# A change to a kernel

A Trainium2 kernel in raw Bass. Each change is traced through the code before it is run; then its result is given, and at the end why.

## The inputs

From the reference program:

~~~python
kernel_name = 'mk_sandwich_d1_jaxref_r4_190b6e'
_drawn_inputs = setup_inputs
def setup_inputs(seed: int=0):
    np.random.seed(seed)
    _w = jnp.asarray
    def _L0_attn_setup():
        import jax, jax.numpy as jnp
        import numpy as np
        H = 16
        def rotate_half(x):
            x1 = x[..., ::2]
            x2 = x[..., 1::2]
            return jnp.concatenate((-x2, x1), axis=-1)
        def rope_cache(n, hd):
            freqs = 10000.0 ** (-jnp.arange(0, hd, 2, dtype=jnp.float32) / hd)
            angles = jnp.arange(n, dtype=jnp.float32)[:, None] * freqs
            sin = jnp.sin(angles)
            cos = jnp.cos(angles)
            sin = jnp.stack([sin, sin], axis=-1).reshape(n, hd)
            cos = jnp.stack([cos, cos], axis=-1).reshape(n, hd)
            return (sin, cos)
        key = jax.random.key(seed)
        k1, k2, k3 = jax.random.split(key, 3)
        dim, inner = (256, 256)
        x = jax.random.normal(k1, (2, 512, dim), dtype=jnp.float32)
        w_qkv = jax.random.normal(k2, (dim, 3 * inner), dtype=jnp.float32) * dim ** (-0.5)
        w_out = jax.random.normal(k3, (inner, dim), dtype=jnp.float32) * inner ** (-0.5)
        b_out = jnp.zeros((dim,), dtype=jnp.float32)
        return {'x': x, 'w_qkv': w_qkv, 'w_out': w_out, 'b_out': b_out}
    _L0_attn_in = _L0_attn_setup()
    def _L0_ffn_setup():
        import jax, jax.numpy as jnp
        import numpy as np
        TOP_K = 2
        key = jax.random.key(seed)
        ks = jax.random.split(key, 7)
        B, L, D, H, E, S = (2, 512, 256, 128, 16, 512)
        s = lambda fan_in: (1.0 / np.sqrt(fan_in)).astype(np.float32)
        return {'x': jax.random.normal(ks[0], (B, L, D), jnp.float32), 'gate_w': jax.random.normal(ks[1], (E, D), jnp.float32) * s(D), 'w1': jax.random.normal(ks[2], (E, H, D), jnp.float32) * s(D), 'w2': jax.random.normal(ks[3], (E, D, H), jnp.float32) * s(H), 'sfc1': jax.random.normal(ks[4], (S, D), jnp.float32) * s(D), 'sfc2': jax.random.normal(ks[5], (S, D), jnp.float32) * s(D), 'sfc3': jax.random.normal(ks[6], (D, S), jnp.float32) * s(S)}
    _L0_ffn_in = _L0_ffn_setup()
    _d = {'L0_attn_x': _L0_attn_in['x'], 'L0_attn_w_qkv': _L0_attn_in['w_qkv'], 'L0_attn_w_out': _L0_attn_in['w_out'], 'L0_attn_b_out': _L0_attn_in['b_out'], 'L0_ffn_gate_w': _L0_ffn_in['gate_w'], 'L0_ffn_w1': _L0_ffn_in['w1'], 'L0_ffn_w2': _L0_ffn_in['w2'], 'L0_ffn_sfc1': _L0_ffn_in['sfc1'], 'L0_ffn_sfc2': _L0_ffn_in['sfc2'], 'L0_ffn_sfc3': _L0_ffn_in['sfc3']}
    _x0 = _d['L0_attn_x']
    _d['L0_attn_x'] = jax.random.normal(jax.random.fold_in(jax.random.key(seed), 1), (8, 512, 256), dtype=_x0.dtype)
    del _x0
    return _d
def setup_inputs(seed=0):
    import zlib
    import numpy as np
    out = dict(_drawn_inputs(seed))
    spreads = {'L0_attn_b_out': (0.0, 0.1)}
    factors = {}
    for name, (base, spread) in spreads.items():
        noise = np.random.default_rng([zlib.crc32(name.encode()), seed]).standard_normal(out[name].shape)
        drawn = base * np.exp(spread * noise) if base else spread * noise
        out[name] = jnp.asarray(drawn.astype(out[name].dtype))
    for name, factor in factors.items():
        out[name] = (out[name] * factor).astype(out[name].dtype)
    return out
~~~

## The kernel

This version passes the check below. Parts that the changes do not touch are left out, as marked.

~~~python
import concourse.bass as bass
from concourse import mybir
from contextlib import ExitStack
B, N, D, H, HD = 8, 512, 256, 16, 16
P = 128
QT = N // P
DC = D // P
GH = 4
NG = H // GH
EPS = 1e-5
F32 = mybir.dt.float32
F32R = mybir.dt.float32r
# ... lines 13 to 17 left out
def attention(nc, ctx, x_in, w_qkv, cos_in, sin_in, ident_in, rows_in, X, O, ident, ident_r):
    def sb(name, shape, dt=F32):
        return ctx.enter_context(nc.sbuf_tensor(name, shape, dt))
    def ps(name, shape):
        return ctx.enter_context(nc.psum_tensor(name, shape, F32))
    def sem(name):
        return ctx.enter_context(nc.semaphore(name))
# ... lines 25 to 42 left out
    qk = [sb(f"qk{i}", [P, QT, 2 * D]) for i in range(2)]
    v_aug = [sb(f"v_aug{i}", [P, QT, H, 2 * HD]) for i in range(2)]
    turned_hi = [sb(f"turned_hi{k}", [P, N], F32R) for k in "qk"]
    turned_lo = [sb(f"turned_lo{k}", [P, N], F32R) for k in "qk"]
# ... lines 47 to 51 left out
    turned = nc.dram_tensor("turned", (2, 2, 2, P, N), F32, kind="Internal").ap()
    negmax = [sb(f"negmax{i}", [P, QT, GH]) for i in range(2)]
    parts = sb("parts", [P, QT * GH, 2])
    part_r = sb("part_r", [P, QT * GH], F32R)
    max_rows = sb("max_rows", [2 * GH, N], F32R)
    o_t = sb("o_t", [P, N])
    rden = sb("rden", [P, QT * GH])
    score = ps("score", [P, 2, N])
    ring = [ps(f"ring{i}", [P, 2, N]) for i in range(2)]
# ... lines 61 to 68 stand in the diff
        sem(x) for x in "var_done rstd_done xn_done xt_ps xth_done xtl_done".split())
    qk_ps, qk_out, v_ps, v_done, rope_part, rope_part_v, rope_sum, qk_done = (
        sem(x) for x in "qk_ps qk_out v_ps v_done rope_part rope_part_v rope_sum qk_done".split())
    turn_ps, high_done, low_done, nat_ps, max_done, nm_hi, nm_done = (
        sem(x) for x in "turn_ps high_done low_done nat_ps max_done nm_hi nm_done".split())
    mt_ps, mt_done, sc_ps, exp_done, av_ps, ot_done, nt_ps, rden_done, on_done = (
        sem(x) for x in "mt_ps mt_done sc_ps exp_done av_ps ot_done nt_ps rden_done on_done".split())
    stored, placed = ([sem(f"{x}{k}") for k in "qk"] for x in ("stored", "placed"))
    max_placed = [sem(f"max_placed{i}") for i in range(2)]
    x_v = x_in.rearrange("b (t p) d -> p (b t) d", p=P)
    w_v = w_qkv.rearrange("(c p) n -> p c n", p=P)
    NGT = B * NG
    FILLS = 20
    LEAD = 14
    ROUNDS = [(G, r) for G in range(-5, NGT) for r in range(8)]
    TAIL = [(NGT, r) for r in range(4)]
    def natural_at(G, r):
        n = G * 8 + r + LEAD
        return (n // 8, n // 4 % 2, n % 4) if 0 <= n < NGT * 8 else None
    def av_at(G, r):
        if r % 2:
# ... lines 90 to 105 stand in the diff
        if (G, r) in FIRST:
            return FIRST[G, r]
        if r == 5:
# ... lines 109 to 120 stand in the diff
        return Gn * 8 + p * 4 + t
    def rope_products(engine, t, a, b, done):
        heads = lambda x: x.rearrange("p (h d) -> p h d", d=HD)
        src = heads(qk_raw[t % 2][:, :])
        c = cos[:, t, :].unsqueeze(1).broadcast_to([P, 2 * H, HD])
        engine.tensor_tensor(heads(a), src, c, ALU.mult).then_inc(done, 1)
        for half in range(2):
            cols = slice(8 * half, 8 * half + 8)
            engine.tensor_tensor(heads(b)[:, :, cols], src[:, :, 1 - half::2],
                                 sin[:, t, cols].unsqueeze(1).broadcast_to([P, 2 * H, 8]), ALU.mult).then_inc(done, 1)
    def wait_placed(engine, J, kind):
        engine.wait_ge(placed[kind], 16 * 6 * (J + 1))
    def operands(G, p):
# ... lines 134 to 148 stand in the diff
                sp.wait_ge(done, J * 2 + kind + 1)
                sp.dma_start(turned[J % 2, kind, part], src[kind][:, :].bitcast(F32)).then_inc(stored[kind], 16)
        def place(J, kind):
            sp.wait_ge(stored[kind], 32 * (J + 1))
            if J >= 3:
                sp.wait_ge(sc_ps, (J - 3) * 32 + 32)
            st = (q_st, k_st)[kind][J % 3]
            for off, part in ((0, 0), (16, 1 - kind), (32, kind)):
                heads = turned[J % 2, kind, part].rearrange("(h a d) n -> a d h n", a=2, d=HD)
                for a in range(2):
                    sp.dma_start(st[64 * a + off:64 * a + off + HD, :, :].bitcast(F32), heads[a]).then_inc(placed[kind], 16)
# ... lines 160 to 167 left out
        for i in range(3):
            for st, rows in ((q_st, zero_rows), (k_st, one_rows)):
                for a in range(2):
                    sp.dma_start(st[i][64 * a + 48:64 * a + 64, :, :].bitcast(F32),
                                 rows[:, :].unsqueeze(1).broadcast_to([HD, 4, N])).then_inc(rows_set, 16)
        sp.wait_ge(rows_set, 16 * 12)
# ... lines 174 to 203 stand in the diff
    def gpsimd_engine(pool):
        nc.gpsimd.memset(halves[:, :], -0.5)
        nc.gpsimd.memset(zero[:, :], 0.0).then_inc(zero_done, 1)
        nc.gpsimd.memset(zero_rows[:, :], 0.0)
        nc.gpsimd.memset(one_rows[:, :], 1.0).then_inc(consts, 1)
        for i in range(2):
            last = nc.gpsimd.memset(v_aug[i][:, :, :, :], 1.0)
        last.then_inc(ones_v, 1)
        pool.wait_ge(ones_v, 1)
        def row_scale(b):
            pool.wait_ge(var_done, b + 1)
# ... lines 215 to 221 stand in the diff
                pool.wait_ge(qk_done, n)
            if b > 1 and t == 0:
                pool.wait_ge(turn_ps, (b - 1) * QT)
# ... lines 225 to 230 stand in the diff
            maxima = negmax[Gn % 2][:, :, :].rearrange("p t i -> p (t i)")
            pool.wait_ge(max_done, Gn * 8 + 8)
            if Gn > 0:
                pool.wait_ge(mt_ps, Gn)
            nc.gpsimd.tensor_copy(part_r[:, :], maxima).then_inc(nm_hi, 1)
            pool.wait_ge(nm_hi, Gn + 1)
            nc.gpsimd.tensor_copy(parts[:, :, 0], part_r[:, :].bitcast(F32)).then_inc(nm_done, 1)
            nc.gpsimd.tensor_tensor(parts[:, :, 1], maxima, part_r[:, :].bitcast(F32), ALU.subtract).then_inc(nm_done, 1)
# ... lines 239 to 262 stand in the diff
                act.wait_ge(xt_ps, b * DC + n + 1)
                if b > 0 and n == 0:
                    act.wait_ge(v_ps, b * 2)
                nc.scalar.copy(xt_hi[:, n, :], bank[:, :]).then_inc(xth_done, 1)
            if what == "qk":
                act.wait_ge(qk_ps, b * QT + n + 1)
                if b * QT + n > 1:
                    act.wait_ge(qk_done, b * QT + n - 1)
                nc.scalar.copy(qk_raw[n % 2][:, :], bank[:, :]).then_inc(qk_out, 1)
            if what == "v":
                act.wait_ge(v_ps, b * 2 + n + 1)
                if b > 1 and n == 0:
# ... lines 275 to 286 stand in the diff
                    act.wait_ge(max_placed[(Gm - 1) % 2], 64 * ((Gm - 1) // 2 + 1))
                nc.scalar.copy(max_rows[:, :], misc[0:2 * GH, :]).then_inc(mt_done, 1)
            elif what != "n":
                a_job(Gm, what, p)
        def out_job(G):
            act.wait_ge(av_ps, G * QT + QT)
            if G > 0:
                act.wait_ge(nt_ps, G)
            nc.scalar.copy(o_t[:, :], av[:, :]).then_inc(ot_done, 1)
        act.wait_ge(tables, 48)
        nc.scalar.copy(ident_r[:, :], ident[:, :]).then_inc(w_hi_done, 1)
        act.wait_ge(w_loaded, 16)
# ... lines 299 to 305 stand in the diff
                before = G * QT + r // 2 - 1
                if before > 0:
                    act.wait_ge(av_ps, before)
                for a in range(2):
                    act.wait_ge(sc_ps, R * 2 + a + 1)
                    nc.scalar.activation(probs[r // 2 % 2][r % 2][:, a, :], score[:, a, :], ACT.Exp,
# ... lines 312 to 316 left out
        out_job(NGT - 1)
    def vector_engine(dve):
        def norm_stats(b, t):
            dve.sem_inc(held, 1)
            nc.vector.bn_stats(stats[:, t, :], X[:, b * QT + t, :]).then_inc(stats_done, 1)
# ... lines 322 to 328 left out
        def norm_apply(b, t):
            if t == 0:
                dve.wait_ge(rstd_done, b + 1)
                if b > 0:
                    dve.wait_ge(qk_done, b * QT)
                if b > 0:
                    dve.wait_ge(xt_ps, b * DC)
            nc.vector.tensor_scalar(xn[:, t, :], X[:, b * QT + t, :], meanvar[:, t, 0:1], rstd[:, t:t + 1],
                                    ALU.subtract, ALU.mult).then_inc(xn_done, 1)
        def xt_low(b, c, bank=misc):
# ... lines 339 to 347 stand in the diff
            if t == 0 and p == 0 and Gn > 1:
                dve.wait_ge(nm_done, (Gn - 1) * 2)
            nc.vector.tensor_reduce(negmax[Gn % 2][:, t, 2 * p:2 * p + 2], ring[t % 2][:, :, :], AX.X, ALU.max,
                                    negate=True).then_inc(max_done, 1)
        def normalise(Gn):
            b, g = Gn // NG, Gn % NG
            dve.wait_ge(nt_ps, Gn + 1)
            if Gn > 0:
                dve.wait_ge(on_done, Gn)
            view = misc[:, :].rearrange("p (t i) -> p t i", i=2 * HD)
            nc.vector.reciprocal(rden[:, :], view[:, :, HD]).then_inc(rden_done, 1)
            dve.wait_ge(rden_done, Gn + 1)
            nc.vector.tensor_tensor(
                O[:, b * QT:(b + 1) * QT, g * GH * HD:(g + 1) * GH * HD].rearrange("p t (i j) -> p t i j", i=GH),
                view[:, :, 0:HD].rearrange("p (t i) j -> p t i j", t=QT),
                rden[:, :].rearrange("p (t i) -> p t i", t=QT).unsqueeze(3).broadcast_to([P, QT, GH, HD]),
                ALU.mult).then_inc(on_done, 1)
        dve.wait_ge(x_first, 16)
        for t in range(QT):
            norm_stats(0, t)
        norm_aggregate(0)
        dve.wait_ge(w_hi_done, 2)
        nc.vector.tensor_tensor(w_lo[:, :, :], w_raw[:, :, :], w_hi[:, :, :].bitcast(F32),
                                ALU.subtract).then_inc(w_split, 1)
        for t in range(QT):
# ... lines 373 to 379 stand in the diff
        dve.wait_ge(tables, 48)
        for t in (1, 3):
            dve.wait_ge(qk_out, t + 1)
            pa, pb = (probs[1][0][:, i, :] for i in range(2))
            rope_products(nc.vector, t, pa, pb, rope_part_v)
            dve.wait_ge(rope_part_v, (t // 2 + 1) * 3)
            nc.vector.tensor_tensor(qk[0][:, t, :], pa, pb, ALU.add).then_inc(rope_sum, 1)
# ... lines 387 to 392 stand in the diff
                before = "n", NGT - 1, 0
            if before and before[0] == "xt":
# ... lines 395 to 412 stand in the diff
        def a_job(b, what, n, bank=misc):
            if what == "xt":
                if n == 0:
                    pe.wait_ge(xn_done, b * QT + QT)
                for t in range(QT):
                    last = nc.tensor.transpose(bank[:, t * P:(t + 1) * P], xn[:, t, n * P:(n + 1) * P], ident[:, :])
                last.then_inc(xt_ps, 1)
                return
            if what == "qk":
                if n == 0:
                    pe.wait_ge(xtl_done, b * DC + DC)
                tiles, cols, width = [n], slice(0, 2 * D), 2 * D
            else:
                tiles, cols, width = [2 * n, 2 * n + 1], slice(2 * D, 3 * D), D
            terms = [(k, t, c, x, w) for k, t in enumerate(tiles) for c in range(DC)
                     for x, w in ((xt_lo, w_hi), (xt_hi, w_lo), (xt_hi, w_hi))]
            for j, (k, t, c, x, w) in enumerate(terms):
                last = nc.tensor.matmul(bank[:, k * width:(k + 1) * width], x[:, c, t * P:(t + 1) * P], w[:, c, cols],
                                        start=j == 0, stop=j == len(terms) - 1, skip_group_check=True)
# ... lines 432 to 438 stand in the diff
                pe.wait_ge(low_done, Gm * 2 + n + 1)
            elif what == "m":
                pe.wait_ge(mt_done, Gm + 1)
            elif what == "n":
                pe.wait_ge(on_done, Gm + 1)
            elif what == "xt":
                pe.wait_ge(xtl_done, Gm * DC + n + 1)
            elif what == "qk":
# ... lines 447 to 462 stand in the diff
                    last = nc.tensor.transpose(misc[0:2 * GH, t * P:(t + 1) * P],
                                               parts[:, t * GH:t * GH + GH, :].rearrange("p i c -> p (i c)"), ident[:, :])
                last.then_inc(mt_ps, 1)
            elif what == "n":
                pe.wait_ge(ot_done, Gm + 1)
                for t in range(QT):
                    last = nc.tensor.transpose(misc[:, t * P:(t + 1) * P], o_t[:, t * P:(t + 1) * P], ident[:, :])
                last.then_inc(nt_ps, 1)
            else:
                a_job(Gm, what, p)
        def natural_scores(Gn, p, t):
            if t == 0:
                for kind in range(2):
                    wait_placed(pe, Gn // 2, kind)
# ... lines 477 to 479 left out
            half = ring[t % 2]
            for a in range(2):
                rows = slice(64 * a, 64 * a + 48)
                last = nc.tensor.matmul(half[:, a, :], q[rows, t * P:(t + 1) * P], k[rows, :],
# ... lines 484 to 491 left out
            q, k = operands(G, p)
            rows = slice(64 * a, 64 * a + 64)
            nc.tensor.matmul(score[:, a, :], k[rows, kt * P:(kt + 1) * P], q[rows, :], start=True, stop=True).then_inc(sc_ps, 1)
        def attend(G, kt):
            b, g = G // NG, G % NG
# ... lines 497 to 502 stand in the diff
                last = nc.tensor.matmul(av[32 * i:32 * i + 32, :], v_aug[b % 2][:, kt, g * GH + i, :],
                                        probs[kt % 2][i // 2][:, i % 2, :], start=kt == 0, stop=kt == QT - 1)
            last.then_inc(av_ps, 1)
        pe.wait_ge(w_hi_done, 2)
        pe.wait_ge(xn_done, QT)
        read_out = {"xt": xtl_done, "qk": qk_out, "v": v_done}
        for job, (what, n) in enumerate(A_JOBS):
            if job == DC:
                pe.wait_ge(w_split, 1)
                pe.wait_ge(xtl_done, DC)
            elif job > DC:
# ... lines 514 to 520 stand in the diff
            if natural_at(G, r):
                natural_scores(*natural_at(G, r))
            if 0 <= G < NGT:
                scores(G, r % 2, r // 2, 1)
            if av_at(G, r):
                attend(*av_at(G, r))
            if misc_at(G, r):
                misc_job(misc_at(G, r))
        attend(NGT - 1, QT - 1)
        misc_job(("n", NGT - 1, 0))
    return sync_engine, gpsimd_engine, scalar_engine, vector_engine, tensor_engine
NT = B * QT
E, HID = 16, 128
# ... lines 534 to 546 left out
def for_rows(engine, row):
    row(0)
    with engine.Fori(1, B) as b:
# ... lines 550 to 564 left out
def feed_forward(nc, ctx, w_out, b_out, gate_t, experts_t, iota_in, upper_in, steps_in, rows128_in, rows_in, rows_out, out, X, O, ident):
    def sb(name, shape, dt=F32):
        return ctx.enter_context(nc.sbuf_tensor(name, shape, dt))
    def sem(name):
        return ctx.enter_context(nc.semaphore(name))
# ... lines 570 to 573 left out
    CHUNK = ALL // B
# ... lines 575 to 601 left out
    def in_row(b):
        return not isinstance(b, int) or 0 <= b < B
    def row_steps(engine, step):
        for s in range(4):
            step(s)
        with engine.Fori(4, B - 1) as s:
            step(s)
        for s in range(B - 1, B + 3):
            step(s)
    with ExitStack() as sub:
        psem = lambda name: sub.enter_context(nc.semaphore("p_" + name))
        sbt = lambda name, shape, dt=F32: sub.enter_context(nc.sbuf_tensor("p_" + name, shape, dt))
        bank = lambda name, shape: sub.enter_context(nc.psum_tensor("p_" + name, shape, F32))
        small_in, small_hi, small_lo = (psem(x) for x in "small_in small_hi small_lo".split())
        raw_in, raw_hi, raw_lo = ([psem(f"{x}{h}") for h in range(2)] for x in ("raw_in", "raw_hi", "raw_lo"))
        flat_s, ta_s, ha_s, la_s, proj_s, bn1_s, ag1_s, var1_s, pow1_s, nmr1_s = (
            psem(x) for x in "flat ta ha la proj bn1 ag1 var1 pow1 nmr1".split())
        z_s, x1_s, bn2_s, ag2_s, var2_s, pow2_s, nmr2_s = (psem(x) for x in "z x1 bn2 ag2 var2 pow2 nmr2".split())
        x2_s, tc_s, keep_s, hc_s, lc_s, gate_s, lt_s, lg_s, chain_s, gap_s, ratio_s, route_s = (
            psem(x) for x in "x2 tc keep hc lc gate lt lg chain gap ratio route".split())
# ... lines 622 to 643 left out
        bank_a = [bank(f"a{c}", [P, N]) for c in range(DC)]
        bank_y = [bank(f"y{c}", [P, 2, D]) for c in range(2)]
        bank_c = [bank(f"c{c}", [P, N]) for c in range(DC)]
        bank_g = bank("g", [P, N])
        bank_l = bank("l", [P, QT, E])
# ... lines 649 to 687 left out
        def scalar(act):
            def split(s, h):
                act.wait_ge(raw_in[h], (s + 1) * 16)
                nc.scalar.copy(portion(s, h, 0), raw[h][:, :].rearrange("p (a r) -> p a r", r=P)).then_inc(raw_hi[h], 1)
            def copy_heads(b):
                if later(b):
                    act.wait_ge(ta_s, b * DC)
                nc.scalar.copy(heads[:, :, :], tiles_of(O, b)).then_inc(flat_s, 1)
            def step(s):
                if in_row(s):
                    for c in range(DC):
# ... lines 699 to 701 left out
                        nc.scalar.copy(ta_hi[:, c, :], bank_a[c][:, :]).then_inc(ha_s, 1)
                b = s - 2
                if in_row(b):
# ... lines 705 to 708 left out
                    for t in range(QT):
                        nc.scalar.activation(x2[:, t, :], one(X, b * QT + t), ACT.Identity,
                                             bias=nmr[1][:, t:t + 1], scale=rstd[1][:, t:t + 1]).then_inc(x2_s, 1)
                b = s - 3
                if in_row(b):
# ... lines 714 to 716 left out
                    nc.scalar.copy(lt[:, :], bank_g[0:E, :]).then_inc(lt_s, 1)
# ... lines 718 to 724 left out
                if in_row(b):
                    for c in range(DC):
# ... lines 727 to 729 left out
                        nc.scalar.copy(tc_hi[:, c, :], bank_c[c][:, :]).then_inc(hc_s, 1)
# ... lines 731 to 735 left out
                if in_row(s):
                    split(s, 0)
                    split(s, 1)
            act.wait_ge(small_in, 80)
            nc.scalar.copy(small_h[:, :], small_raw[:, :]).then_inc(small_hi, 1)
            copy_heads(0)
            row_steps(act, step)
        def vector(dve):
# ... lines 744 to 759 left out
            def step(s):
# ... lines 761 to 779 left out
                if in_row(b):
                    dve.wait_ge(z_s, b * QT + QT)
                    nc.vector.tensor_tensor(tiles_of(X, b), tiles_of(X, b), tiles_of(O, b), ALU.add).then_inc(x1_s, 1)
# ... lines 783 to 788 left out
                if in_row(b):
                    dve.wait_ge(x1_s, b + 1)
                    statistics(1, b, lambda t: one(X, b * QT + t), bn2_s, ag2_s, var2_s)
# ... lines 792 to 814 left out
        def tensor(pe):
            def transposes(banks, src, sem):
                for c in range(DC):
                    for t in range(QT):
                        last = nc.tensor.transpose(banks[c][:, t * P:(t + 1) * P], src[:, t, c * P:(c + 1) * P], ident[:, :])
                    last.then_inc(sem, 1)
# ... lines 821 to 825 left out
            def step(s):
# ... lines 827 to 832 left out
                if in_row(s - 3):
# ... lines 834 to 837 left out
                    for t in range(QT):
                        last = nc.tensor.transpose(bank_l[:, t, :], lt[:, t * P:(t + 1) * P], ident[0:E, 0:E])
                    last.then_inc(lg_s, 1)
                if in_row(s):
                    pe.wait_ge(la_s, s * DC + DC)
                    for k in range(2):
                        if later(s):
                            pe.wait_ge(z_s, s * QT - 2 + 2 * k)
                        for t in (2 * k, 2 * k + 1):
                            cols = slice(t * P, (t + 1) * P)
                            for bias_part in (small_l, small_h):
                                nc.tensor.matmul(bank_y[k][:, t % 2, :], first_row[:, :], bias_part[:, BIAS:BIAS + D],
                                                 start=t % 2 == 0 and bias_part is small_l, stop=False, skip_group_check=True)
# ... lines 851 to 866 left out
    HALF = B // 2
# ... lines 868 to 872 left out
    def shared_expert(stack, name, b0, moved_s, counted_s):
        (flat_s, tr_s, hi_s, lo_s, a_s, g_s, silu_s, h_s, hh_s, hl_s, y_s, out_s) = (
            stack.enter_context(nc.semaphore(f"{name}_{x}")) for x in "flat tr hi lo a g silu h hh hl y out".split())
# ... lines 876 to 882 left out
        class Steps:
            banks, out = bank_y, out_s
            def copy_row(act, r):
                if later(r):
                    act.wait_ge(tr_s, r * DC)
                nc.scalar.copy(flat[:, :, :], tiles_of(O, b0 + r)).then_inc(flat_s, 1)
            def high(act, r):
                for c in range(DC):
# ... lines 891 to 893 left out
                    nc.scalar.copy(t_hi[:, c, :], bank_t[c][:, :]).then_inc(hi_s, 1)
            def silus(act, r, n):
# ... lines 896 to 903 left out
                nc.scalar.copy(h_hi[n % 2][:, :], silu[n % 2][:, :]).then_inc(hh_s, 1)
            def keep(act, r):
# ... lines 906 to 908 left out
                for k in range(2):
                    nc.scalar.copy(O[:, bass.ds((b0 + r) * QT + 2 * k, 2), :].rearrange("p t d -> p (t d)"), bank_y[k][:, :]).then_inc(out_s, 1)
# ... lines 911 to 922 left out
            def transposes(pe, r):
# ... lines 924 to 926 left out
                for c in range(DC):
                    for t in range(QT):
                        last = nc.tensor.transpose(bank_t[c][:, t * P:(t + 1) * P], flat[:, t, c * P:(c + 1) * P], ident[:, :])
# ... lines 930 to 963 left out
    with ExitStack() as sub:
        psem = lambda name: sub.enter_context(nc.semaphore(name))
        sbt = lambda name, shape, dt=F32: sub.enter_context(nc.sbuf_tensor(name, shape, dt))
        in_s, hot_s, const_s, pe_s, chain_s, place_s, moved_s, row_s = (psem("s_" + x) for x in "in hot const pe chain place moved row".split())
# ... lines 968 to 978 left out
        place = sbt("place", [P, NT, E])
# ... lines 980 to 990 left out
        def scalar(act):
# ... lines 992 to 1000 left out
            nc.scalar.copy(upper_r[:, :], upper[:, :]).then_inc(const_s, 1)
# ... lines 1002 to 1013 left out
        def vector(dve):
# ... lines 1015 to 1030 left out
            chain.step(nc.vector.tensor_reduce(end[0][:, :], wide, AX.X, ALU.add))
# ... lines 1032 to 1039 left out
            chain.step(nc.vector.tensor_reduce(owner[:, :], passed[:, :, :], AX.X, ALU.add))
# ... lines 1041 to 1045 left out
            chain.step(nc.vector.tensor_tensor(place[:, :, :], bank_in, base[:, :].unsqueeze(1).broadcast_to([P, NT, E]), ALU.add))
            chain.step(nc.vector.tensor_tensor(place[:, 1:NT, :], place[:, 1:NT, :], run[src][:, 0:NT - 1, :], ALU.add))
            for k in range(2):
                chain.step(nc.vector.tensor_tensor(chosen[k][:, :, :], hot[k][:, :, :], place[:, :, :], ALU.mult))
            for k in range(2):
                chain.step(nc.vector.tensor_reduce(slots[:, :, k], chosen[k][:, :, :], AX.X, ALU.add))
# ... lines 1052 to 1058 left out
        def gpsimd(pool):
            pool.wait_ge(place_s, 1)
            for b in range(B):
# ... lines 1062 to 1065 left out
                if b < HALF or b == B - 1:
# ... lines 1067 to 1069 left out
    with ExitStack() as sub:
        psem = lambda name: sub.enter_context(nc.semaphore(name))
        sbt = lambda name, shape, dt=F32: sub.enter_context(nc.sbuf_tensor(name, shape, dt))
        (xt_s, xhi_s, xlo_s, h_s, pre_s, silu_s, gt_s, ghi_s, glo_s, y_s, yb_s) = (
            psem("m_" + x) for x in "xt xhi xlo h pre silu gt ghi glo y yb".split())
# ... lines 1075 to 1084 left out
        bank = lambda name: [sub.enter_context(nc.psum_tensor(f"m_{name}{i}", [P, D], F32)) for i in range(2)]
        bank_x, bank_h, bank_g, bank_y = bank("bx"), bank("bh"), bank("bg"), bank("by")
# ... lines 1087 to 1108 left out
        def gpsimd(pool):
            def store(four, half):
                pool.wait_ge(yb_s, four * 4 + 4)
                pool.dma_start(out_v[bass.ds(four, 1)].rearrange("a p f d -> p (a f) d"), y[half][:, :, :]).then_inc(store_s[half], 16)
            with pool.Fori(0, TILES // 8) as eight:
                for half in range(2):
                    store(eight * 2 + half, half)
            for half in range(2):
                pool.wait_ge(store_s[half], 16 * (TILES // 8))
        def scalar(act):
            def step(s, i, eight):
# ... lines 1120 to 1124 left out
                if valid(s):
# ... lines 1126 to 1128 left out
                    nc.scalar.copy(x_hi[i % 2][:, :], bank_x[i % 2][:, :]).then_inc(xhi_s, 1)
                if valid(s - 4):
                    j = (i - 4) % 8
                    before = eight if j < 4 else eight - 1
                    act.wait_ge(y_s, s - 3)
                    if j % 4 == 0 and later(before):
                        act.wait_ge(store_s[j // 4], before * 16)
                    nc.scalar.copy(y[j // 4][:, j % 4, :], bank_y[j % 2][:, :]).then_inc(yb_s, 1)
                if valid(s - 2):
# ... lines 1138 to 1140 left out
                    nc.scalar.copy(g_hi[i % 2][:, :], bank_g[i % 2][:, 0:P]).then_inc(ghi_s, 1)
            for_tiles(act, step, 4)
        def vector(dve):
            def step(s, i, eight):
# ... lines 1145 to 1147 left out
                if valid(s - 1):
# ... lines 1149 to 1152 left out
                    nc.vector.tensor_reduce(pre[q][:, :], bank_h[q][:, :].rearrange("p (k r) -> p r k", k=2), AX.X, ALU.add).then_inc(pre_s, 1)
# ... lines 1154 to 1157 left out
        def tensor(pe):
            at_r = [pe.alloc_register(name=f"expert_at{j}") for j in range(8)]
            def step(s, i, eight):
# ... lines 1161 to 1163 left out
                if valid(s):
# ... lines 1165 to 1167 left out
                    for c in range(DC):
                        last = nc.tensor.transpose(bank_x[i % 2][:, c * P:(c + 1) * P], rows[i // 2][:, i % 2, c * P:(c + 1) * P], ident[:, :])
# ... lines 1170 to 1182 left out
                if valid(s - 2):
# ... lines 1184 to 1186 left out
                    nc.tensor.transpose(bank_g[i % 2][:, 0:P], g[i % 2][:, :], ident[:, :]).then_inc(gt_s, 1)
# ... lines 1188 to 1198 left out
    with ExitStack() as sub:
        psem = lambda name: sub.enter_context(nc.semaphore("e_" + name))
        sbt = lambda name, shape, dt=F32: sub.enter_context(nc.sbuf_tensor("e_" + name, shape, dt))
        (sum0_s, sum_s, bn_s, ag_s, var_s, pow_s, nmr_s, z_s, res_s, out_s, held) = (
            psem(x) for x in "sum0 sum bn ag var pow nmr z res out held".split())
# ... lines 1204 to 1212 left out
        def sync(sp):
            def row(b):
                sp.wait_ge(res_s, b + 1)
                sp.dma_start(out_v[:, bass.ds(b * QT, QT), :], tiles_of(X, b)).then_inc(out_s, 16)
            for_rows(sp, row)
            sp.wait_ge(out_s, 16 * B)
        def gpsimd(pool):
# ... lines 1220 to 1224 left out
            for b in range(B):
# ... lines 1226 to 1233 left out
            scale_row(B - 1)
        def scalar(act):
            def normalise(b):
                act.wait_ge(nmr_s, b + 1)
                for t in range(QT):
                    nc.scalar.activation(one(O, b * QT + t), one(O, b * QT + t), ACT.Identity,
                                         bias=nmr[:, t:t + 1], scale=rstd[:, t:t + 1]).then_inc(z_s, 1)
            def pair(j, has_next):
# ... lines 1242 to 1247 left out
                if later(j):
                    normalise(j * 2 - 2)
# ... lines 1250 to 1253 left out
                if later(j):
                    normalise(j * 2 - 1)
# ... lines 1256 to 1259 left out
            normalise(B - 2)
            normalise(B - 1)
# ... lines 1262 to 1264 left out
        def vector(dve):
# ... lines 1266 to 1292 left out
            def residual(b):
                dve.wait_ge(z_s, b * QT + QT)
                nc.vector.tensor_tensor(tiles_of(X, b), tiles_of(X, b), tiles_of(O, b), ALU.add).then_inc(res_s, 1)
# ... lines 1296 to 1329 left out
            scale_of_mean(B - 2)
# ... lines 1331 to 1334 left out
            variances(B - 1)
            residual(B - 2)
            scale_of_mean(B - 1)
            residual(B - 1)
        run_block(nc, sync=sync, gpsimd=gpsimd, scalar=scalar, vector=vector, tensor=tensor)
def transformer_layer(nc, x, w_qkv, w_out, b_out, gate_t, experts_t, cos, sin, ident_in, iota,
                      upper, steps, rows128, rows_in, rows_out, out):
    with ExitStack() as ctx:
        X = ctx.enter_context(nc.sbuf_tensor("X", [P, NT, D], F32))
        O = ctx.enter_context(nc.sbuf_tensor("O", [P, NT, D], F32))
        ident = ctx.enter_context(nc.sbuf_tensor("identity", [P, P], F32))
        ident_r = ctx.enter_context(nc.sbuf_tensor("identity_r", [P, P], F32R))
        with ExitStack() as sub:
            sync, gpsimd, scalar, vector, tensor = attention(nc, sub, x, w_qkv, cos, sin, ident_in, rows_in,
                                                               X, O, ident, ident_r)
            run_block(nc, sync, gpsimd, scalar, vector, tensor)
        with ExitStack() as sub:
            feed_forward(nc, sub, w_out, b_out, gate_t, experts_t, iota, upper, steps,
                         rows128, rows_in, rows_out, out, X, O, ident)
def kernel(L0_attn_x, L0_attn_w_qkv, L0_attn_w_out, L0_attn_b_out, L0_ffn_gate_w, L0_ffn_w1, L0_ffn_w2,
# ... lines 1355 to 1388 left out
    aps = {k: nc.dram_tensor("in_" + k, a.shape, mybir.dt.from_np(a.dtype), kind="ExternalInput").ap()
           for k, a in inputs.items()}
    out = nc.dram_tensor("out", (B, N, D), F32, kind="ExternalOutput").ap()
    rows_in, rows_out = (nc.dram_tensor(name, (TILES * P, D), F32, kind="Internal").ap() for name in ("rows_in", "rows_out"))
# ... lines 1393 to 1395 left out
~~~

## The check

Each version is built for the chip and then run in the instruction-level simulator with its race detector on. The run must end, and the outputs must be finite and agree with the reference within bounds. A version can fail by a data race, a semaphore race, a deadlock, NaN or inf, wrong values, a read of memory that it has not written, or a refusal by the build. The simulator fills memory that was never written with NaN and refuses most reads of bytes that still belong to an earlier tile. The race detector takes semaphore waits and drains, with what follows from them, as order. Queue order serves between TensorE's matmuls and transposes, except in the row-tile case below; on another engine it does not order a compute instruction's write after an earlier compute instruction's read, whatever the distance. It also counts as data races, when nothing orders them, two engines on one PSUM bank and 32-partition quadrant, reads included; two matmuls from different row tiles of one tiling mode into one bank and quadrant; and two Pool instructions in which different Q7 cores both read or both write the same 16 partitions, the cores being counted from each operand's start partition. A wait on an engine's compute instruction covers its earlier compute instructions. Most reads of SBUF or PSUM bytes last written under another tensor's name are refused, padding included.

## Change 1, to the kernel above

~~~diff
--- before.py
+++ after.py
@@ -61,8 +61,8 @@
     av = ps("av", [P, N])
     misc = ps("misc", [P, N])
     held = sem("held")
-    zero_done, filled, x_first, x_rest, w_loaded, tables = (
-        sem(x) for x in "zero_done filled x_first x_rest w_loaded tables".split())
+    zero_done, filled, x_first, x_second, x_rest, w_loaded, tables = (
+        sem(x) for x in "zero_done filled x_first x_second x_rest w_loaded tables".split())
     w_hi_done, w_split, consts, rows_set, ones_v, stats_done, aggr_done = (
         sem(x) for x in "w_hi_done w_split consts rows_set ones_v stats_done aggr_done".split())
     var_done, rstd_done, xn_done, xt_ps, xth_done, xtl_done = (
@@ -90,16 +90,11 @@
             return None
         Ga, kt = (G, r // 2 - 1) if r else (G - 1, QT - 1)
         return (Ga, kt) if 0 <= Ga < NGT else None
-    A_JOBS = [("xt", 0), ("xt", 1), ("qk", 0), ("qk", 1), ("qk", 2), ("v", 0), ("qk", 3), ("v", 1)]
-    FIRST = {(-5, 1): ("turn", 0, 0), (-5, 4): ("turn", 0, 1), (-5, 6): ("turn", 1, 0), (-4, 0): ("turn", 1, 1),
-             (-2, 2): ("xt", 1, 0), (-2, 4): ("xt", 1, 1), (-2, 6): ("qk", 1, 0), (-1, 0): ("qk", 1, 1),
-             (-1, 4): ("qk", 1, 2), (-1, 6): ("qk", 1, 3), (0, 5): ("turn", 2, 0), (0, 7): ("turn", 2, 1),
-             (1, 0): ("turn", 3, 0), (1, 2): ("turn", 3, 1), (0, 4): None, (0, 6): None, (1, 1): ("xt", 2, 0), (1, 4): ("xt", 2, 1),
-             (1, 6): ("qk", 2, 0), (2, 0): ("qk", 2, 1), (2, 2): ("qk", 2, 2), (2, 4): ("qk", 2, 3), (3, 1): None,
-             (3, 2): ("turn", 4, 0)}
-    STEADY = {(0, 0): ("turn", 1), (0, 1): ("v", 0), (0, 2): ("v", 1), (0, 4): ("xt", 0), (0, 6): ("xt", 1),
-              (1, 1): ("qk", 0), (1, 6): ("qk", 1), (2, 0): ("qk", 2), (2, 4): ("qk", 3),
-              (3, 1): ("turn", 0), (3, 4): ("turn", 0), (3, 6): ("turn", 1)}
+    A_JOBS = [("xt", 0), ("xt", 1), ("qk", 0), ("qk", 1), ("qk", 2), ("v", 0), ("qk", 3), ("v", 1), ("turn", 0), ("turn", 1)]
+    FIRST = {(-2, 5): ("turn", 1, 0), (-1, 0): ("turn", 1, 1)}
+    STEADY = {(0, 0): ("v", 4, 0), (0, 1): ("turn", 4, 1), (0, 2): ("v", 4, 1), (0, 4): ("xt", 8, 0), (0, 7): ("xt", 8, 1),
+              (1, 1): ("turn", 3, 2), (1, 7): ("turn", 3, 3), (2, 1): ("qk", 6, 0), (2, 4): ("qk", 6, 1), (2, 7): ("qk", 6, 2),
+              (3, 1): ("qk", 5, 3), (3, 7): ("turn", 5, 0)}
     def misc_at(G, r):
         if r == 3:
             return ("m", G + 1, 0) if 0 <= G + 1 < NGT else None
@@ -109,12 +104,11 @@
             return ("n", G - 1, 0) if G > 0 else None
         if (G % NG, r) not in STEADY:
             return None
-        what, n = STEADY[G % NG, r]
-        if what == "turn":
-            b = (G + 5) // NG
-            return (what, 2 * b + n, int((G % NG, r) in ((0, 0), (3, 4)))) if 2 <= b < B else None
-        b = {"v": G + 4, "xt": G + 8, "qk": G // NG * NG + 8}[what] // NG
-        return (what, b, n) if (1 if what == "v" else 2) <= b < B else None
+        what, ahead, n = STEADY[G % NG, r]
+        b = (G + ahead) // NG
+        if not 1 <= b < B:
+            return None
+        return (what, 2 * b + n // 2, n % 2) if what == "turn" else (what, b, n)
     MISC = [(G, r, misc_at(G, r)) for G, r in ROUNDS if misc_at(G, r)] + [(NGT, 1, ("n", NGT - 1, 0))]
     MISC_BEFORE = {now[2]: before[2] for before, now in zip(MISC, MISC[1:])}
     def number(Gn, p, t):
@@ -134,15 +128,14 @@
         return (st[G // 2 % 3][:, G % 2 * 2 + p, :] for st in (q_st, k_st))
     def norm_at(G):
         b = (G + 9) // NG
-        return 2 if G == 0 else b if G % NG == 3 and 3 <= b < B else None
+        return b if G % NG == 3 and 2 <= b < B else None
     def sync_engine(sp):
         sp.dma_start(X[:, 0:QT, :], x_v[:, 0:QT, :]).then_inc(x_first, 16)
         sp.dma_start(w_raw[:, :, :], w_v).then_inc(w_loaded, 16)
         sp.dma_start(ident[:, :], ident_in).then_inc(tables, 16)
         sp.dma_start(cos[:, :, :], cos_in.rearrange("(t p) d -> p t d", p=P)).then_inc(tables, 16)
         sp.dma_start(sin[:, :, :], sin_in.rearrange("(t p) d -> p t d", p=P)).then_inc(tables, 16)
-        for b in range(1, B):
-            sp.dma_start(X[:, b * QT:(b + 1) * QT, :], x_v[:, b * QT:(b + 1) * QT, :]).then_inc(x_rest, 16)
+        sp.dma_start(X[:, QT:2 * QT, :], x_v[:, QT:2 * QT, :]).then_inc(x_second, 16)
         fill = rows_in.rearrange("(n s p) d -> n p s d", n=FILLS, p=P)
         def store(J, kind):
             for part, (src, done) in enumerate(((turned_hi, high_done), (turned_lo, low_done))):
@@ -174,30 +167,25 @@
         for J in range(2):
             for kind in range(2):
                 store(J, kind)
+            for kind in range(2):
                 place(J, kind)
+            if J == 0:
+                for b in range(2, B):
+                    sp.dma_start(X[:, b * QT:(b + 1) * QT, :], x_v[:, b * QT:(b + 1) * QT, :]).then_inc(x_rest, 16)
         for G in range(-1, NGT):
-            J = G // 2 + 2
-            if G == 0:
-                store(2, 0)
-            if G == 1:
-                store(2, 1)
-                place(2, 0)
-                place(2, 1)
-                store(3, 0)
-                store(3, 1)
-            if G % NG == 3 and 3 < (G + 5) // 2 < NGT // 2:
-                store((G + 5) // 2, 0)
-                store((G + 5) // 2, 1)
-            loading = G > 0 and G % 2 == 0 and J < NGT // 2
-            if loading:
-                place(J, 0)
-            if G % NG == 0 and G > 0 and J + 1 < NGT // 2:
-                store(J + 1, 0)
-                store(J + 1, 1)
+            turn, b = G % NG, (G + NG) // NG
+            if turn < 2 and 1 <= b < B:
+                store(2 * b + turn, 0)
+                store(2 * b + turn, 1)
+            if turn == 2 and 1 <= b < B:
+                place(2 * b + 1, 0)
             if 0 <= G + 1 < NGT:
                 place_maxima(G + 1)
-            if loading:
-                place(J, 1)
+            if turn == 2 and 1 <= b < B:
+                place(2 * b + 1, 1)
+            if turn == 0 and 1 <= b < B:
+                place(2 * b, 0)
+                place(2 * b, 1)
             if 0 <= G < FILLS:
                 sp.dma_start(fill[G], zero[:, :].unsqueeze(1).broadcast_to([P, fill.shape[2], D])).then_inc(filled, 16)
         sp.wait_ge(filled, 16 * FILLS)
@@ -215,7 +203,7 @@
             if b > 0:
                 pool.wait_ge(xn_done, b * QT)
             nc.gpsimd.tensor_tensor(rstd[:, :], vareps[:, :], halves[:, :], ALU.pow).then_inc(rstd_done, 1)
-        def rope(b, t, elsewhere=2):
+        def rotated(b, t):
             n = b * QT + t
             pool.wait_ge(qk_out, n + 1)
             if n > 0:
@@ -225,6 +213,8 @@
             if t == 0 and b > 0:
                 pool.wait_ge(xt_ps, (b + 1) * DC)
             rope_products(nc.gpsimd, t, rope_a, rope_b, rope_part)
+        def rope_add(b, t, elsewhere=2):
+            n = b * QT + t
             pool.wait_ge(rope_part, (n - elsewhere) * 3 + 3)
             nc.gpsimd.tensor_tensor(qk[b % 2][:, t, :], rope_a, rope_b, ALU.add).then_inc(qk_done, 1)
         def max_split(Gn):
@@ -239,24 +229,25 @@
         pool.wait_ge(tables, 48)
         row_scale(0)
         for t in (0, 2):
-            rope(0, t, t // 2)
+            rotated(0, t)
+            rope_add(0, t, t // 2)
         row_scale(1)
-        for G in range(-1, NGT):
-            if G == -1:
-                rope(1, 0)
-                rope(1, 1)
-            if G + 1 < NGT:
+        for G in range(-2, NGT):
+            b = (G + 6) // NG
+            if G % NG == 3 and b < B:
+                rotated(b, 2)
+            if 0 <= G + 1 < NGT:
                 max_split(G + 1)
+            if G % NG == 2 and b < B:
+                for t in range(2):
+                    rotated(b, t)
+                    rope_add(b, t)
+            if G % NG == 3 and b < B:
+                rope_add(b, 2)
+                rotated(b, 3)
+                rope_add(b, 3)
             if norm_at(G) is not None:
                 row_scale(norm_at(G))
-            if G == -1:
-                rope(1, 2)
-                rope(1, 3)
-            b = G // NG + 2
-            if G > 0 and G % NG in (1, 2) and b < B:
-                for t in range(QT):
-                    if (t >= (1 if b == 2 else 2)) == (G % NG == 2):
-                        rope(b, t)
     def scalar_engine(act):
         def a_job(b, what, n, bank=misc):
             if what == "xt":
@@ -275,12 +266,14 @@
                     act.wait_ge(av_ps, (b - 1) * NG * QT)
                 nc.scalar.copy(v_aug[b % 2][:, 2 * n:2 * n + 2, :, 0:HD].rearrange("p t h d -> p (t h) d"),
                                bank[:, :].rearrange("p (h d) -> p h d", d=HD)).then_inc(v_done, 1)
+        def turned_high(J, kind, bank=misc):
+            act.wait_ge(turn_ps, J * 2 + kind + 1)
+            if J > 0:
+                act.wait_ge(stored[kind], 32 * J)
+            nc.scalar.copy(turned_hi[kind][:, :], bank[:, :]).then_inc(high_done, 1)
         def misc_job(what, Gm, p):
             if what == "turn":
-                act.wait_ge(turn_ps, Gm * 2 + p + 1)
-                if Gm > 0:
-                    act.wait_ge(stored[p], 32 * Gm)
-                nc.scalar.copy(turned_hi[p][:, :], misc[:, :]).then_inc(high_done, 1)
+                turned_high(Gm, p)
             elif what == "m":
                 act.wait_ge(mt_ps, Gm + 1)
                 if Gm > 0:
@@ -299,7 +292,10 @@
         nc.scalar.copy(w_hi[:, :, :], w_raw[:, :, :]).then_inc(w_hi_done, 1)
         act.wait_ge(ones_v, 1)
         for job, (what, n) in enumerate(A_JOBS):
-            a_job(0, what, n, (misc, av)[job % 2])
+            if what == "turn":
+                turned_high(0, n, (misc, av)[job % 2])
+            else:
+                a_job(0, what, n, (misc, av)[job % 2])
         for G, r in ROUNDS:
             if G >= 0:
                 R = G * 8 + r
@@ -339,9 +335,9 @@
             dve.wait_ge(xth_done, b * DC + c + 1)
             nc.vector.tensor_tensor(xt_lo[:, c, :], bank[:, :], xt_hi[:, c, :].bitcast(F32),
                                     ALU.subtract).then_inc(xtl_done, 1)
-        def turned_low(J, kind):
+        def turned_low(J, kind, bank=misc):
             dve.wait_ge(high_done, J * 2 + kind + 1)
-            nc.vector.tensor_tensor(turned_lo[kind][:, :], misc[:, :], turned_hi[kind][:, :].bitcast(F32),
+            nc.vector.tensor_tensor(turned_lo[kind][:, :], bank[:, :], turned_hi[kind][:, :].bitcast(F32),
                                     ALU.subtract).then_inc(low_done, 1)
         def row_max(Gn, p, t):
             dve.wait_ge(nat_ps, number(Gn, p, t) + 1)
@@ -373,7 +369,7 @@
             norm_apply(0, t)
         for c in range(DC):
             xt_low(0, c, (misc, av)[c])
-        dve.wait_ge(x_rest, 16 * (B - 1))
+        dve.wait_ge(x_second, 16)
         for t in range(QT):
             norm_stats(1, t)
         norm_aggregate(1)
@@ -387,6 +383,10 @@
             dve.wait_ge(rope_sum, t // 2 + 1)
             dve.wait_ge(qk_done, t)
             dve.sem_inc(qk_done, 1)
+        for kind in range(2):
+            turned_low(0, kind, (misc, av)[kind])
+        for t in range(QT):
+            norm_apply(1, t)
         for G, r in ROUNDS + TAIL:
             before = misc_at(G, r - 1) if r else misc_at(G - 1, 7)
             if (G, r) == (NGT, 2):
@@ -395,18 +395,17 @@
                 xt_low(*before[1:])
             if before and before[0] == "turn":
                 turned_low(*before[1:])
+            if before and before[0] == "n":
+                normalise(before[1])
             if natural_at(G, r):
                 row_max(*natural_at(G, r))
-            if before and before[0] == "n":
-                normalise(before[1])
-            if (G, r) == (-4, 1):
-                for t in range(QT):
-                    norm_apply(1, t)
+            if norm_at(G) == 2 and r == 0:
+                dve.wait_ge(x_rest, 16 * (B - 2))
             if norm_at(G) is not None and r < 4:
                 norm_stats(norm_at(G), r)
             if norm_at(G) is not None and r == 4:
                 norm_aggregate(norm_at(G))
-            if norm_at(G) is not None and r == 6:
+            if norm_at(G) is not None and r == 7:
                 for t in range(QT):
                     norm_apply(norm_at(G), t)
     def tensor_engine(pe):
@@ -432,7 +431,7 @@
             last.then_inc(qk_ps if what == "qk" else v_ps, 1)
         def misc_free(job):
             if job not in MISC_BEFORE:
-                pe.wait_ge(qk_out, QT)
+                pe.wait_ge(low_done, 1)
                 return
             what, Gm, n = MISC_BEFORE[job]
             if what == "turn":
@@ -447,16 +446,18 @@
                 pe.wait_ge(qk_out, Gm * QT + n + 1)
             else:
                 pe.wait_ge(v_done, Gm * 2 + n + 1)
+        def turn_job(J, kind, bank=misc):
+            b, half = J // 2, J % 2
+            pe.wait_ge(qk_done, b * QT + QT)
+            for t in range(QT):
+                last = nc.tensor.transpose(bank[:, t * P:(t + 1) * P], qk[b % 2][:, t, (2 * kind + half) * P:(2 * kind + half + 1) * P],
+                                           ident[:, :])
+            last.then_inc(turn_ps, 1)
         def misc_job(job):
             what, Gm, p = job
             misc_free(job)
             if what == "turn":
-                b, half = Gm // 2, Gm % 2
-                pe.wait_ge(qk_done, b * QT + QT)
-                for t in range(QT):
-                    last = nc.tensor.transpose(misc[:, t * P:(t + 1) * P], qk[b % 2][:, t, (2 * p + half) * P:(2 * p + half + 1) * P],
-                                               ident[:, :])
-                last.then_inc(turn_ps, 1)
+                turn_job(Gm, p)
             elif what == "m":
                 pe.wait_ge(nm_done, Gm * 2 + 2)
                 for t in range(QT):
@@ -497,6 +498,8 @@
             pe.wait_ge(exp_done, G * 16 + kt * 4 + 4)
             if kt == 0:
                 pe.wait_ge(v_done, b * 2 + 2)
+                if G == 0:
+                    pe.wait_ge(low_done, 2)
                 if G > 0:
                     pe.wait_ge(ot_done, G)
             for i in range(GH):
@@ -514,7 +517,10 @@
                 what_before, n_before = A_JOBS[job - 2]
                 if what_before != "xt":
                     pe.wait_ge(read_out[what_before], n_before + 1)
-            a_job(0, what, n, (misc, av)[job % 2])
+            if what == "turn":
+                turn_job(0, n, (misc, av)[job % 2])
+            else:
+                a_job(0, what, n, (misc, av)[job % 2])
         for G, r in ROUNDS:
             if 0 <= G < NGT:
                 scores(G, r % 2, r // 2, 0)
~~~

### Trace

1. Hunks in order.
- Semaphores: `x_second` is added.
- Schedule tables: two "turn" jobs join `A_JOBS`; `FIRST` and `STEADY` are rewritten (bank `misc`, and `av` for the tenth job).
- `misc_at`: the row comes from `(G + ahead) // NG`.
- `norm_at`: row 2 now falls at G=-1.
- Sync: row 1 of X signals `x_second`; rows 2..7 load after `place(0,·)`; the store/place order changes.
- Pool: `rope` is split into `rotated` and `rope_add`; the loop starts at G=-2.
- ACT: `turned_high` takes a bank. DVE: `turned_low` takes a bank; `norm_apply(1)` moves into the preamble; `normalise` goes before `row_max`; `norm_apply` moves to r=7.
- PE: `turn_job` takes a bank; first `misc_free` waits `low_done` 1; `attend` waits `low_done` 2 at G=0.

2. Job order. Counters such as `turn_ps` need J, kind in rising order. Turns: preamble J=0 kinds 0,1; (-2,5) J=1 kind 0; (-1,0) J=1 kind 1; (-1,7), b=4//4=1, J=2 kind 0; (0,1) J=2 kind 1; (1,1) and (1,7) J=3; (3,7) J=4 kind 0; the last are (23,7), (24,1), (25,1), (25,7) for J=14,15. Rising, 32 in all. Row 1: xt at (-4,4),(-4,7); qk at (-2,1),(-2,4),(-2,7),(-1,1); v at (0,0),(0,2). (-2,5) is found in `FIRST` before the `r == 5` test, and no key lands on r=3. Row 7: xt at G=20, qk at G=22 and (23,1), v at G=24. Nothing is lost or doubled.

3. Banks in the preamble. Job 8 (turn 0) uses `misc`, last held by job 6 (qk 3): `read_out` gives `qk_out` 4. Job 9 uses `av`, last held by job 7 (v 1): `v_done` 2. ACT picks the same `(misc, av)[job % 2]`, DVE `(misc, av)[kind]`. DVE's read follows `high_done`, so ACT and DVE do not meet in the bank. Next user of `misc` is xt(1,0), not in `MISC_BEFORE`, so `pe.wait_ge(low_done, 1)` covers both reads. Next user of `av` is attend(0,0), held by `pe.wait_ge(low_done, 2)`. Closed.

4. Does the preamble hang? PE's turn 0 needs `qk_done` 4: Pool t=0, DVE t=1, Pool t=2, DVE t=3. DVE before that needs `x_second`, which sync issues without waiting. DVE's `turned_low(0,0)` comes after its own rope work. `norm_apply(1)` needs `rstd_done` 2, `qk_done` 4, `xt_ps` 2; Pool's `row_scale(1)` follows its two ropes and needs only `var_done` 2 and `xn_done` 4, both earlier on DVE. It runs through.

5. `rotated`/`rope_add`. At n=4, `rope_add` waits (4-2)*3+3=9: two Pool tiles of row 0 and this one. For t=0, 2 of row 0 the values are 3 and 6. With `rotated(b,2)` ahead of `max_split`, can `rope_a` be overwritten under the add? `rotated(b,3)` waits `qk_done` n after `rope_add(b,2)`. The wait on `turn_ps` (b-1)*4 at t=0 still precedes any write of `qk[b%2]`. Closed.

6. Pool around G=-2..3. G=-2: b=1, tiles 0,1, needing `qk_out` 5,6. ACT's copy n=6 needs `qk_done` 5, n=7 needs 6; both come from those tiles. G=-1: `rotated(1,2)` needs `qk_out` 7 from (-2,7); `max_split(0)` needs `max_done` 8, row maxima up to (-1,1); then tile 3 and `row_scale(2)`, needing `var_done` 3 from DVE (-1,4). DVE at (-1,7) waits `rstd_done` 3, `qk_done` 8, `xt_ps` 4; PE reached (-1,3) on `nm_done` 2 only, before that. No cycle. Middle trip, G=2: `max_split(3)` needs `max_done` 32, at (2,1), then tiles with `qk_out` 9,10. ACT (2,7) waits `qk_done` 9, (3,1) waits 10. G=3: `rotated(2,2)` needs `qk_out` 11 from (2,7), `max_split(4)` needs row maxima at (3,1), tile 3 needs `qk_out` 12. `row_scale(3)` needs DVE (3,4). DVE blocks at (3,7) only. Last: G=22, 23 give b=7, and G=26 gives b=8, excluded.

7. `xt_hi`, `xt_lo`, `v_aug`. xt(2,0) at (0,4) waits `v_ps` 4, and v(1,1) is at (0,2). v(2) at G=4 waits `av_ps` 16, whose last attend(3,3) is in (4,0) ahead of the misc job. `xn`: xt(1) waits `xn_done` 8; later norms wait `xt_ps`. Ordered.

8. Shared `misc` in the rounds. Example: qk(1,2) at (-2,7) follows turn(1,0); `low_done` 3 comes from DVE round (-2,6), at the top of the round. v(1,0) at (0,0) follows turn(2,0): `low_done` 5, DVE round (0,0), after `norm_apply(2)` closed by step 6. `normalise` before `row_max` at r=6 waits `nt_ps` from PE (G,5), which needs earlier row maxima only.

9. DRAM `turned[J % 2]`. Can `store(2,0)` overwrite what `place(0,·)` still reads? `store` waits only `high_done`/`low_done`. Turn J=2 is issued at (-1,7), and PE passed `wait_placed` for J=0, both kinds, at natural n=0, round (-2,2). J=3 at (1,1) follows the wait for J=1 at (0,2); J=4 at (3,7) follows (2,2); J=5 at (5,1) follows (4,2). The DMA page of the Trainium skill says queue position does not order two DMAs; the completion count through PE does it here. `turned_hi` is protected by ACT's `stored[kind]` 32*J, and `turned_lo` by `high_done` after it.

10. Sync deadlock. G=0: store(2,·) needs (0,1); `place_maxima(1)` matches m at (0,3); place(2,·) then serves natural Gn=4 at (2,2). G=1: `store(3,1)` waits for (1,7) ahead of `place_maxima(2)`. Does PE need the latter sooner? Scores G=2 start at (2,0), and both they and ACT's m(3) at (2,3) wait on it. G=2: `place(3,0)` needs `sc_ps` 32, complete at (1,7). G=4: place(4) needs `sc_ps` 64, complete at (3,7). Ends at G=26. No cycle; the stall is time only.

11. `placed` counts. place(1) depends on turn(1) after PE's wait for J=0. place(2) follows `place_maxima(1)`, whose transposed maxima come from (0,3), after the wait at (0,2), if it waits for `mt_done` (body left out). `place(3,1)` likewise follows m at (2,3). `place(3,0)` is gated by `sc_ps` 32 at (1,7), earlier than PE's wait for J=2 at (2,2), so PE's wait does not show completion of `place(2,0)` first. Might two batches meet that wait? The earlier loop issued `place(3,0)` at the same gate, and now fewer batches have this overlap, but that alone is no proof. It stays a residual doubt; lines 160-167 and 477-479 are left out.

12. `x_rest`: six loads, 96, awaited at G=-1 r=0 before `norm_stats(2,0)`. They sit behind place(0) on sync, which needs only turn 0. `x_second` is a single 16. `stored` waits follow their own store directly. No tile grows.

13. Weighing. Riskiest new access: the preamble turn in `av` and `misc`, closed by `low_done` 2 and 1; next the DRAM reuse, closed by `wait_placed` ahead of each turn. Step 11 leaves the `placed[0]` overlap as a doubt, and the change does not widen it. The forecast is a pass.

Verdict before the run: it passes the check (chance of passing: 84 in 100).

### Result

The version passed the check.

## Why change 1 passed

A near version deadlocked:

~~~text
DeadlockException: Deadlock detected!
simulate(): machine quiescent with 18 timeline(s) still parked — deadlock:
  Core 0: ACT waits for PE, PE waits for ACT.
  The program has branches, so an instruction said to be still to come may never run.
  Core 0: ACT is stuck at I-1127 (EventSemaphore, just before kernel.py:262): qk_ps (Sem121) is 6 and must be >= 7. PE I-3973 (Matmult, kernel.py:429) would add 1, but comes 5 instructions after I-3968, where PE is stuck; 24 more instructions would add to it.
[cut]
~~~

From that version to this one:

~~~diff
--- before.py
+++ after.py
@@ -92,5 +92,5 @@
         return (Ga, kt) if 0 <= Ga < NGT else None
     A_JOBS = [("xt", 0), ("xt", 1), ("qk", 0), ("qk", 1), ("qk", 2), ("v", 0), ("qk", 3), ("v", 1), ("turn", 0), ("turn", 1)]
-    FIRST = {(-2, 4): ("turn", 1, 0), (-2, 6): ("turn", 1, 1)}
+    FIRST = {(-2, 5): ("turn", 1, 0), (-1, 0): ("turn", 1, 1)}
     STEADY = {(0, 0): ("v", 4, 0), (0, 1): ("turn", 4, 1), (0, 2): ("v", 4, 1), (0, 4): ("xt", 8, 0), (0, 7): ("xt", 8, 1),
               (1, 1): ("turn", 3, 2), (1, 7): ("turn", 3, 3), (2, 1): ("qk", 6, 0), (2, 4): ("qk", 6, 1), (2, 7): ("qk", 6, 2),
~~~

Every round has one `misc` job slot, and `misc_at` looks it up in `FIRST` before `STEADY`. A `FIRST` key that coincides with a live `STEADY` slot therefore silently deletes that job. The line that keeps it right is `FIRST = {(-2, 5): ("turn", 1, 0), (-1, 0): ("turn", 1, 1)}`. At G=-2 the `STEADY` rows hold qk at r=1, 4, 7, and at G=-1 they hold qk at r=1 and turn at r=7, so r=5 and r=0 are free.

The near version used `(-2, 4)`, which is `("qk", 6, 1)` for row 1, so qk(1,1) vanished. The message fits: `qk_ps` is 4 from row 0, plus qk(1,0) and qk(1,2), making 6. ACT's copy for qk(1,2) waits `b * QT + n + 1` = 7. The next increment is qk(1,3), whose `misc_free` waits `qk_out` 7. ACT, stopped before its copy for qk(1,2), has raised `qk_out` only to 5, which closes the cycle.

The counts agree: I-3968 to I-3973 spans the six matmuls of one qk job, and 6 + 1 + 24 = 31 increments against the 32 that eight rows require. The rule comes from the code; the message confirms it.

On a chip. No chip run of this version is shown, and a pass in the simulator leaves that open.

The trace in hindsight. The forecast was right. Step 2 decided it: it lists qk(1,1) at (-2,4) beside the turns at (-2,5) and (-1,0) and finds nothing lost, which is exactly what the near version broke.

Step 6 is false in "PE reached (-1,3) on `nm_done` 2 only": `misc_free` before m(0) also waits `qk_out` 8, since qk(1,3) precedes it. Its conclusion stands, because that copy needs `qk_done` 6 from Pool's earlier tiles. Step 12's "`stored` waits follow their own store directly" is not exact either: `place_maxima(2)` stands between `store(3,·)` at G=1 and `place(3,0)` at G=2. It does no harm, since no later store on that semaphore is issued before the wait.

The pass settles, for the checker, step 11's open doubt about `placed[0]`. Steps 10 and 11 rested partly on left-out lines (`place_maxima`, the waits in the score code).

To carry over. When a schedule mixes an override table with a periodic one, expand both for the first rows and check that no override key displaces a live job. Count jobs against the absolute semaphore values their consumers wait for.
